# A change to a kernel

A Trainium2 kernel in raw Bass. Each change is traced through the code before it is run; then its result is given, and at the end why.

## The inputs

From the reference program:

~~~python
kernel_name = 'mk_conv_preact_d2_conv_nhwc128_1a83eb'
~~~

The reference program's inputs, by name, type and shape:

~~~text
x: float32 [4, 32, 128, 128]
L0_conv_norm1_w: float32 [1]
L0_conv_norm1_b: float32 [1]
L0_conv_Kcw: float32 [1, 32, 32, 17, 2]
L0_conv_Ksw: float32 [32, 1]
L0_conv_Qcw: float32 [1, 32, 32, 17, 2]
L0_conv_Qsw: float32 [32, 1]
L0_conv_Vcw: float32 [1, 32, 32, 17, 2]
L0_conv_Vsw: float32 [32, 1]
L0_conv_Pcw: float32 [32, 1, 64, 33, 2]
L0_conv_Psw: float32 [1, 32]
L0_conv_attn_w: float32 [1]
L0_conv_attn_b: float32 [1]
L0_conv_norm2_w: float32 [1]
L0_conv_norm2_b: float32 [1]
L0_conv_m0cw: float32 [1, 1, 64, 33, 2]
L0_conv_m0sw: float32 [1, 1]
L0_conv_m1cw: float32 [1, 1, 64, 33, 2]
L0_conv_m1sw: float32 [1, 1]
L0_conv_mon_w: float32 [1]
L0_conv_mon_b: float32 [1]
L1_conv_weight_real: float32 [32, 32, 128, 65]
L1_conv_weight_imag: float32 [32, 32, 128, 65]
~~~

## The kernel

This version passes the check below. Parts that the changes do not touch are left out, as marked.

~~~python
import math
import numpy as np
import concourse.bass as bass
from concourse import mybir
from contextlib import ExitStack
F32 = mybir.dt.float32
ALU = mybir.AluOpType
ACT = mybir.ActivationFunctionType
AX = mybir.AxisListType
NB, NT, NHD = 4, 32, 32
HH = WW = 128
NI = NB * NT
NG = 32
KW, KH = 33, 64
M2 = KW * KH
RW, RH = 17, 32
NUN = 3 * RW + 1
NCH = NUN // 4
GI = 8
NGRP = NI // GI
GPB = NT // GI
EPS = 1e-5
KWF = WW // 2 + 1
CB = 3
NBLK = KW // CB
MB = CB * KH
PB = 4
NCK = NHD // PB
# ... lines 29 to 34 stand in the diff
    n = np.arange(128)
    k = np.concatenate([np.arange(32), np.arange(-32, 0)])
    j = np.arange(KW)
    ph = 2 * np.pi * np.outer(n, k) / 128
    c["fh"] = np.concatenate([np.cos(ph), -np.sin(ph)], 1) / 128
    th = 2 * np.pi * np.outer(n, j) / 128
    c["fw1"] = np.stack([np.cos(th), -np.sin(th)], 2).reshape(128, -1) / 128
    c["fw2"] = np.stack([np.sin(th), np.cos(th)], 2).reshape(128, -1) / 128
    c["eh"] = np.concatenate([np.cos(ph).T, -np.sin(ph).T], 0)
    wt = np.where(j == 0, 1.0, 2.0)[:, None]
    c["cw"] = np.concatenate([wt * np.cos(th).T, -wt * np.sin(th).T], 0)
    c["ident"] = np.eye(128)
    c["ones"] = np.ones((128, 128))
    b = np.arange(128) // 32
    c["bmean"] = (b[:, None] == b[None, :]) / 32.0
    c["sel"] = (np.arange(128)[:, None] == 32 * np.arange(4)[None, :]) * 1.0
    c["gmean"] = (n[:, None] // 4 == n[None, :] // 4) / 4.0
    def sym(rows_in, rows_out):
        m = np.zeros((2, len(rows_in), 2, len(rows_out)))
        for a, ki in enumerate(rows_in):
            for o, ko in enumerate(rows_out):
                for s in (0, 1):
                    if ki == ko:
                        m[s, a, s, o] += 0.5
                    if ki == -ko:
                        m[s, a, s, o] += 0.5 if s == 0 else -0.5
        return m.reshape(2 * len(rows_in), 2 * len(rows_out))
    c["sym"] = sym(k, k)
    kr = np.concatenate([np.arange(16), np.arange(-16, 0)])
    c["symv"] = sym(kr, k)
    c["symr"] = sym(kr, kr)
    cm = np.zeros((NUN, RH))
    for f in range(3):
        cm[f * RW:f * RW + RW] = 64 * 2.0
        cm[f * RW] = 64 * np.where(kr == -16, 2.0, 1.0)
    cm = cm.reshape(NCH, 128).T
    c["cm"] = cm
    wg = np.zeros((128, KW))
    inside = (k >= -16) & (k < 16)
    for kw in range(KW):
        if kw == 0:
            w = np.where(np.abs(k) <= 16, 0.0, 1.0)
            wg[:, 0] = np.concatenate([w, np.where(k == -32, 0.0, w)])
        elif kw < 32:
            w = np.where(inside, 0.0, 2.0) if kw < RW else np.full(64, 2.0)
            wg[:, kw] = np.concatenate([w, w])
    c["wg"] = 64 * wg
    s = sym(k, k)
    r = list(k).index(-32)
    s[:, r] = 0
    s[:, 64 + r] = 0
    s[r, r] = 1
    c["ny"] = 64 * (s @ s.T)
    ka, kb = np.arange(65), np.arange(1, 64)
    c["qh"] = np.concatenate([np.cos(2 * np.pi * np.outer(n, ka) / 128), np.sin(2 * np.pi * np.outer(n, kb) / 128)], 1) / 128
    kf = np.arange(KWF)
    tf = 2 * np.pi * np.outer(n, kf) / 128
    cc, ss = np.cos(tf) / 128, np.sin(tf) / 128
    c["wa"] = np.concatenate([cc, -ss], 1)
    c["wb8"] = np.concatenate([-ss, -cc], 1)
    slot = np.concatenate([np.arange(64), -np.arange(1, 65)])
    ps = 2 * np.pi * np.outer(slot, n) / 128
    c["ec"] = np.cos(ps)
    c["es"] = -np.sin(ps)
    wf = np.where((kf == 0) | (kf == 64), 1.0, 2.0)[:, None]
    c["cf"] = np.concatenate([wf * np.cos(tf).T, -wf[1:64] * np.sin(tf).T[1:64]], 0)
    return {k2: np.ascontiguousarray(v, dtype=np.float32) for k2, v in c.items()}
def bc(ap, dim, n):
    v = ap.unsqueeze(dim)
    shape = list(v.shape)
    shape[dim] = n
    return v.broadcast_to(shape)
class Chain:
    def __init__(self, eng, sem):
        self.eng, self.sem, self.n = eng, sem, 0
    def link(self, ins):
        self.n += 1
        ins.then_inc(self.sem, 1)
        self.eng.wait_ge(self.sem, self.n)
class Root:
# ... lines 115 to 127 left out
def wait(eng, sem, value):
    if not (isinstance(value, int) and value <= 0):
        eng.wait_ge(sem, value)
# ... lines 131 to 134 left out
def build(nc, a, c, out):
# ... lines 136 to 143 left out
    mixd = dram("mixd", (NI, HH, WW))
    ys = dram("ys", (NI, 2 * KW, KH))
    x1s = dram("x1s", (NT, NB, HH, 2 * KWF))
    os_ = dram("os_", (NT, NB, HH, 2 * KWF))
# ... lines 148 to 150 left out
    def sems(name, n):
        return [sem(f"{name}_{i}") for i in range(n)]
    def sem(name):
        assert name not in names
        names.add(name)
        h = nc.alloc_semaphore(name=name)
        if name not in POOL_TRANSFERS:
            held.append(h)
        return h
# ... lines 160 to 167 left out
    with top:
# ... lines 169 to 193 left out
        xa = att.enter_context(nc.sbuf_tensor("xa", [128, HH * WW], F32))
# ... lines 195 to 197 left out
        with ExitStack() as p1:
            def sb(name, shape):
                return p1.enter_context(nc.sbuf_tensor(name, shape, F32))
# ... lines 201 to 230 left out
            s_x = sems("image_rows_loaded", 2)
            s_xd = sems("row_group_loaded", GPB)
            s_w = sem("weights_loaded")
# ... lines 234 to 237 left out
            s_xs = sems("spectrum_stored", 2)
# ... lines 239 to 258 left out
            def _(sp):
                for i in range(4):
                    n = HH * WW // 4
                    sp.dma_start(xa[:, i * n:(i + 1) * n], xf[:, i * n:(i + 1) * n]).then_inc(s_x[i // 2], 16)
                def load(b):
                    for u in range(GPB):
                        wait(sp, s_f1, GPB * b + u + 1 - GPB)
                        sp.dma_start(xd[:, u, :].rearrange("h (g w) -> h g w", g=GI),
                                     x[bass.ds((b * GPB + u) * GI, GI)].rearrange("g h w -> h g w")).then_inc(s_xd[u], 16)
# ... lines 268 to 275 left out
            def _(pool):
                def store(b):
                    for u in range(GPB):
                        g = GPB * b + u
                        pool.wait_ge(s_e2, g + 1)
                        pool.dma_start(xs[bass.ds(g * GI, GI)].rearrange("i m k -> m i k"),
# ... lines 282 to 286 left out
            def _(act):
                for n, t in kept:
                    act.dma_start(t[:, :], c[n]).then_inc(s_const, 16)
                for i, n in enumerate(SCALARS):
                    src = a["L0_conv_" + n]
                    act.dma_start(sc[:, i:i + 1], bass.AP(src.tensor, 0, [[0, 128], [1, 1]])).then_inc(s_const, 16)
                for t, n in ((symv, "symv"), (symr, "symr"), (cm, "cm")):
                    act.dma_start(t[:, :], c[n]).then_inc(s_w, 16)
                for i, n in enumerate(("Ksw", "Qsw", "Vsw", "Psw")):
                    src = a["L0_conv_" + n]
                    act.dma_start(hs[:, i:i + 1], bass.AP(src.tensor, 0, [[1, NHD], [1, 1]])).then_inc(s_w, 16)
                    act.dma_start(rows[:, i, :], bass.AP(src.tensor, 0, [[0, 128], [1, NHD]])).then_inc(s_w, 16)
                for i, n in enumerate(("Kcw", "Qcw", "Vcw")):
                    act.dma_start(kvq[:, i, :], a["L0_conv_" + n].rearrange("a n h w r -> (a n) (h w r)")).then_inc(s_w, 16)
                act.dma_start(praw[:, :, :, :], a["L0_conv_Pcw"].rearrange("n a h w r -> (n a) h w r")).then_inc(s_w, 16)
# ... lines 302 to 305 left out
                def copy_w(b, u):
# ... lines 307 to 309 left out
                    act.activation(xst[:, u % 2], f2[u % 2][:, :].rearrange("m (i k) -> m i k", i=GI),
                                   ACT.Copy).then_inc(s_e2, 1)
                def copy(b):
                    for u in range(GPB):
# ... lines 314 to 316 left out
                        act.activation(yb[:, u % 2], f1[u % 2][:, :].rearrange("w (i r k) -> w r i k", i=GI, r=2),
                                       ACT.Copy, scale=rt[:, 0, b:b + 1]).then_inc(s_dc, 1)
# ... lines 319 to 378 left out
            def _(dve):
# ... lines 380 to 396 left out
                ch.link(V.tensor_tensor(gs[:, 2, :], gs[:, 1, :], gs[:, 2, :], ALU.subtract))
# ... lines 398 to 404 left out
                dve.wait_ge(s_w, 16 * NW)
# ... lines 406 to 415 left out
                ch.link(V.tensor_scalar(tmpg[:, 0, :], tmpg[:, 0, :], v1("mean"), None, ALU.subtract))
# ... lines 417 to 426 left out
                ch.link(V.tensor_tensor(v1("beta"), scalar["norm1_b"], v1("beta"), ALU.subtract))
# ... lines 428 to 451 left out
                ch.link(V.tensor_tensor(t0, t0, t1, ALU.subtract))
                V.tensor_tensor(gg[:, RW:2 * RW], gr, t0, ALU.subtract)
# ... lines 454 to 460 left out
                ch.link(V.tensor_tensor(wt[:, 0], wt[:, 0], pr[:, 1], ALU.subtract))
# ... lines 462 to 464 left out
                V.tensor_tensor(vf[:, 0], wt[:, 1], wt[:, 0], ALU.subtract)
# ... lines 466 to 478 left out
        with ExitStack() as p2:
            def sb(name, shape):
                return p2.enter_context(nc.sbuf_tensor(name, shape, F32))
# ... lines 482 to 554 left out
            def _(act):
                act.wait_ge(s_xt, 16)
                act.activation(xt[:, RW:KW], xt[:, RW:KW], ACT.Copy, scale=v1("alpha")).then_inc(s_xh, 1)
                act.wait_ge(s_fac, 1)
                act.activation(xr[:, 1, 0:RW], xr[:, 0, 0:RW], ACT.Copy)
                act.activation(xr[:, 1, RW:2 * RW], xr[:, 0, 2 * RW:3 * RW], ACT.Copy, scale=-1.0)
                act.activation(xr[:, 1, 2 * RW:3 * RW], xr[:, 0, RW:2 * RW], ACT.Copy, scale=-1.0).then_inc(s_fac2, 1)
                def region(k):
                    for v in range(2):
                        i = 2 * k + v
                        act.wait_ge(s_r, i + 1)
                        act.activation(xrm[:, v, k, :], tp[v][:, 0:NI], ACT.Copy).then_inc(s_rc, 1)
                def gram_copies(kw):
                    act.wait_ge(s_t, kw + 1)
                    wait(act, s_gr, kw - 1)
                    act.activation(xg[:, kw % 2, 0, :], tg[kw % 2][:, 0:NI], ACT.Copy).then_inc(s_tc, 1)
                    if kw < KW - 1:
                        act.activation(xg[:, kw % 2, 1, :], tg[kw % 2][:, 0:NI], ACT.Copy, scale=wg[:, kw:kw + 1]).then_inc(s_tw, 1)
                    else:
                        act.wait_ge(s_ny, 1)
                        act.activation(xg[:, kw % 2, 1, :], pny[:, 0:NI], ACT.Copy).then_inc(s_tw, 1)
# ... lines 576 to 585 left out
                act.activation(npt[:, :, :], pt[:, :, :], ACT.Copy, scale=-1.0).then_inc(s_ex, 1)
# ... lines 587 to 636 left out
            def _(dve):
# ... lines 638 to 664 left out
                V.tensor_tensor(sco[:, :, :], sco[:, :, :], bc(mx[:, :], 2, NT), ALU.subtract).then_inc(s_mx, 1)
# ... lines 666 to 684 left out
        with ExitStack() as p3:
            def sb(name, shape):
                return p3.enter_context(nc.sbuf_tensor(name, shape, F32))
# ... lines 688 to 697 left out
            s_blk = sems("block_loaded", 2)
# ... lines 699 to 703 left out
            s_ms = sems("mixed_images_stored", 2)
            s_sq = sem("squares_summed")
            s_c3 = sem("p3_vector_steps")
            NMX = HH * WW // 512
# ... lines 708 to 717 left out
            def _(sp):
                def load(blk, u, turn):
                    wait(sp, s_qu, NCK * (blk - 1))
                    for j in range(PB):
                        n = NCK * 3 * MB
                        sp.dma_start(wb[32 * j:32 * j + 32, u].rearrange("p k r m -> p (k r m)"),
                                     bass.AP(wv.tensor, (blk + j * NBLK) * n, [[0, 32], [1, n]])).then_inc(s_blk[u], 16)
                        for r in range(3):
                            sp.dma_start(xb[32 * j:32 * j + 32, u, r],
                                         bass.AP(xns.tensor, r * M2 + blk * MB, [[3 * M2, NT], [NT * 3 * M2, NB], [1, MB]])).then_inc(s_blk[u], 16)
                blocks(sp, load)
            @block.gpsimd
            def _(pool):
                mo = mixd.rearrange("i h w -> i (h w)")
                with pool.Fori(0, NMX // 2) as i:
                    for u in range(2):
                        t = 2 * i + u
                        pool.wait_ge(s_mc, t + 1)
                        pool.dma_start(mo[:, bass.ds(t * 512, 512)], ms[:, u]).then_inc(s_ms[u], 16)
# ... lines 737 to 749 left out
            def _(act):
                def mixed(t, u, turn):
# ... lines 752 to 756 left out
                    act.activation(sq[:, :], ms[:, u], ACT.Square,
                                   accum_out=ssq[:, bass.ds(t, 1)]).then_inc(s_sq, 1)
                def block_copy(blk, u):
                    act.wait_ge(s_qu, NCK * (blk + 1))
                    act.activation(pa[:, bass.ds(blk * CB, CB)].rearrange("p w r h -> p r w h"),
                                   acc[u][:, :, :].rearrange("p r (w h) -> p r w h", w=CB), ACT.Copy).then_inc(s_ac, 1)
# ... lines 763 to 765 left out
            def _(pe):
                def mix(t, u, turn):
                    wait(pe, s_mc, t - 1)
                    nc.tensor.matmul(pm[u][:, :], mt[:, :], xa[:, bass.ds(t * 512, 512)], start=True, stop=True).then_inc(s_mm, 1)
# ... lines 770 to 786 left out
            def _(dve):
# ... lines 788 to 797 left out
                ch.link(V.tensor_scalar(v1("mixsq"), v1("mixsq"), 1.0 / (HH * WW), None, ALU.mult))
        att.close()
        yall = keep("yall", [128, NI, WW])
# ... lines 801 to 805 left out
        def complex_product(ch, V, dst, w, src, t):
# ... lines 807 to 810 left out
            ch.link(V.tensor_tensor(dst[:, :, 0], dst[:, :, 0], t, ALU.subtract))
# ... lines 812 to 834 left out
        def to_rows_copy(act, ps, s_tr, s_trc):
            for q in range(0, 2 * KW, 4):
                n = min(4, 2 * KW - q)
                act.wait_ge(s_tr, q // 4 + 1)
                act.activation(tt[:, q:q + n, :], ps[(q // 4) % 2][:, 0:128 * n].rearrange("p (j i) -> p j i", j=n), ACT.Copy).then_inc(s_trc, 1)
# ... lines 840 to 844 left out
        with ExitStack() as p4:
            def sb(name, shape):
                return p4.enter_context(nc.sbuf_tensor(name, shape, F32))
# ... lines 848 to 879 left out
            def _(sp):
                sp.dma_start(xt4, xs.rearrange("i m k -> i (m k)")).then_inc(s_ld, 16)
                src = a["L0_conv_m0cw"]
                sp.dma_start(mraw.rearrange("p h w r -> p (h w r)"), bass.AP(src.tensor, 0, [[0, 128], [1, 2 * M2]])).then_inc(s_mr, 16)
# ... lines 884 to 912 left out
            def _(dve):
# ... lines 914 to 932 left out
                ch.link(V.tensor_tensor(var, e2, e1, ALU.subtract))
# ... lines 934 to 936 left out
                ch.link(V.tensor_tensor(var, var, t, ALU.subtract))
# ... lines 938 to 961 left out
                ch.link(V.tensor_tensor(zp[DC], zp[DC], t, ALU.subtract))
# ... lines 963 to 970 left out
        def lagged(b, u, k, body, *args):
            if k > u:
                if not (isinstance(b, int) and b == 0):
                    body(b - 1, u - k + GPB, *args)
            else:
                body(b, u - k, *args)
        def inverse_h(pe, b, u, ts, pz, s_ts, s_s1, s_z):
# ... lines 978 to 980 left out
            for i in range(GI):
                m = nc.tensor.matmul(pz[:, 128 * i:128 * i + 128], ts[:, u % 2, :, i], eh[:, :], start=True, stop=True)
            m.then_inc(s_s1, 1)
        def inverse_w(pe, b, u, zs, pi, s_z, s_s2, s_add):
# ... lines 985 to 987 left out
            for i in range(GI):
                m = nc.tensor.matmul(pi[:, 128 * i:128 * i + 128], zs[:, u % 2, i, :], cw[:, :], start=True, stop=True)
            m.then_inc(s_s2, 1)
        with ExitStack() as p5:
            def sb(name, shape):
                return p5.enter_context(nc.sbuf_tensor(name, shape, F32))
# ... lines 994 to 1004 left out
            pz = pb("pz5", [2 * KW, GI * 128])
            pi = pb("pi5", [128, GI * 128])
# ... lines 1007 to 1009 left out
            s_mg = sems("p5_mixed_loaded", GPB)
# ... lines 1011 to 1013 left out
            s_yd = sems("hidden_kept", 2)
            s_f1, s_e1, s_f2, s_e2, s_yo = sem("p5_h_transform_done"), sem("p5_h_transform_copied"), sem("p5_w_transform_done"), sem("p5_w_transform_copied"), sems("hidden_spectrum_stored", GPB)
# ... lines 1016 to 1019 left out
            def _(sp):
                def load(b):
                    for u in range(GPB):
                        g = GPB * b + u
                        wait(sp, s_m5, g + 1 - GPB)
                        sp.dma_start(mg[:, u], mixr[:, bass.ds(g * GI, GI), :]).then_inc(s_mg[u], 16)
                per_batch(sp, load)
            @block.gpsimd
            def _(pool):
                def stage(b, u):
                    g = GPB * b + u
                    wait(pool, s_s1, g - 1)
                    nc.gpsimd.tensor_copy(ts[:, u % 2], tt[:, :, bass.ds(g * GI, GI)]).then_inc(s_ts, 1)
                def keep_hidden(b, u):
                    g = GPB * b + u
                    pool.wait_ge(s_y, g + 1)
                    pool.dma_start(yall[:, bass.ds(g * GI, GI), :], yst[:, u % 2]).then_inc(s_yd[u % 2], 16)
                def store(b, u):
                    g = GPB * b + u
                    pool.wait_ge(s_e2, g + 1)
                    pool.dma_start(ys[bass.ds(g * GI, GI)].rearrange("i m k -> m i k"), yo[:, u]).then_inc(s_yo[u], 16)
                def body(b):
                    for u in range(GPB):
                        lagged(b, u, 0, stage)
                        lagged(b, u, 1, keep_hidden)
                        lagged(b, u, 2, store)
# ... lines 1046 to 1054 left out
            def _(pe):
# ... lines 1056 to 1069 left out
                def body(b):
                    for u in range(GPB):
                        lagged(b, u, 0, lambda c_, v: inverse_h(pe, c_, v, ts, pz, s_ts, s_s1, s_z))
                        lagged(b, u, 1, forward_h)
                        lagged(b, u, 0, lambda c_, v: inverse_w(pe, c_, v, zs, pi, s_z, s_s2, s_add))
                        lagged(b, u, 1, forward_w)
# ... lines 1076 to 1081 left out
            def _(act):
                def rows_back(b, u):
# ... lines 1084 to 1086 left out
                    act.activation(zs[:, u % 2], pz[:, :].rearrange("m (i h) -> m i h", i=GI), ACT.Copy).then_inc(s_z, 1)
                def forward_copy(b, u):
# ... lines 1089 to 1091 left out
                    act.activation(yf[:, u % 2], pf[:, :].rearrange("w (i r k) -> w r i k", i=GI, r=2), ACT.Copy).then_inc(s_e1, 1)
# ... lines 1093 to 1101 left out
                def body(b):
                    for u in range(GPB):
                        lagged(b, u, 0, rows_back)
                        lagged(b, u, 1, forward_copy)
                        lagged(b, u, 0, gelu)
# ... lines 1107 to 1109 left out
            def _(dve):
                V = nc.vector
                def scale(b, u):
# ... lines 1113 to 1115 left out
                    V.tensor_tensor(pre[:, u % 2], mg[:, u], bc(c1b[:, bass.ds(g * GI, GI)], 2, WW), ALU.mult).then_inc(s_m5, 1)
                def add(b, u):
                    g = GPB * b + u
                    dve.wait_ge(s_s2, g + 1)
                    dve.wait_ge(s_m5, g + 1)
                    V.tensor_tensor(pre[:, u % 2], pre[:, u % 2], pi[:, :].rearrange("h (i w) -> h i w", i=GI), ALU.add).then_inc(s_add, 1)
                def sum_squares(b, u):
                    g = GPB * b + u
                    dve.wait_ge(s_sqd, g + 1)
                    V.reduce_sum(ysq[:, bass.ds(g * GI, GI)], sq[:, u % 2], axis=AX.X).then_inc(s_rd, 1)
# ... lines 1126 to 1130 left out
                def body(b):
                    for u in range(GPB):
                        lagged(b, u, 0, scale)
                        lagged(b, u, 1, sum_squares)
                        lagged(b, u, 0, add)
                        lagged(b, u, 1, copy_out)
# ... lines 1137 to 1141 left out
                ch.link(V.tensor_scalar(v1("ysq"), pq[:, 0:1], 1.0 / (HH * WW), None, ALU.mult))
        with ExitStack() as p6:
            def sb(name, shape):
                return p6.enter_context(nc.sbuf_tensor(name, shape, F32))
# ... lines 1146 to 1171 left out
            def _(sp):
                sp.dma_start(flat[:, 0:2 * M2], ys.rearrange("i m k -> i (m k)")).then_inc(s_ld, 16)
                src = a["L0_conv_m1cw"]
                sp.dma_start(mraw.rearrange("p h w r -> p (h w r)"), bass.AP(src.tensor, 0, [[0, 128], [1, 2 * M2]])).then_inc(s_ld, 16)
# ... lines 1176 to 1192 left out
            def _(dve):
# ... lines 1194 to 1225 left out
                ch.link(V.tensor_tensor(t, v1("ysq"), t, ALU.subtract))
# ... lines 1227 to 1238 left out
                ch.link(V.tensor_tensor(zp[DC], zp[DC], t, ALU.subtract))
                mulv(ch, V, t, v1("g"), v1("mu"))
                ch.link(V.tensor_tensor(zp[DC], zp[DC], t, ALU.subtract))
# ... lines 1242 to 1251 left out
        with ExitStack() as p7:
            def sb(name, shape):
                return p7.enter_context(nc.sbuf_tensor(name, shape, F32))
# ... lines 1255 to 1261 left out
            pz = pb("pz7", [2 * KW, GI * 128])
            pi = pb("pi7", [128, GI * 128])
            pf = pb("pf7", [128, GI * 128])
            s_qh = sem("p7_matrix_loaded")
            s_mg = sems("p7_images_loaded", 2)
# ... lines 1267 to 1269 left out
            s_add, s_k = sem("layer0_output_ready"), sems("layer0_output_kept", 2)
# ... lines 1271 to 1275 left out
            def _(sp):
                sp.dma_start(qh[:, :], c["qh"]).then_inc(s_qh, 16)
                def load(b, u):
                    g = GPB * b + u
                    wait(sp, s_q7, g - 1)
                    sp.dma_start(mg[:, u % 2], mixr[:, bass.ds(g * GI, GI), :]).then_inc(s_mg[u % 2], 16)
                    sp.dma_start(xg[:, u % 2], xr7[:, bass.ds(g * GI, GI), :]).then_inc(s_mg[u % 2], 16)
# ... lines 1283 to 1287 left out
            def _(pool):
                V = nc.gpsimd
                def scale(b, u):
                    g = GPB * b + u
                    pool.wait_ge(s_mg[u % 2], 32 * (nth(b, u) + 1))
                    V.tensor_tensor(mg[:, u % 2], mg[:, u % 2], bc(c2b[:, bass.ds(g * GI, GI)], 2, WW), ALU.mult).then_inc(s_m7, 1)
                def keep_output(b, u):
                    g = GPB * b + u
                    pool.wait_ge(s_add, g + 1)
                    pool.dma_start(yall[:, bass.ds(g * GI, GI), :], xn[:, u % 2]).then_inc(s_k[u % 2], 16)
                def body(b):
                    for u in range(GPB):
                        lagged(b, u, 0, scale)
                        lagged(b, u, 1, keep_output)
# ... lines 1302 to 1306 left out
            def _(pe):
# ... lines 1308 to 1315 left out
                def body(b):
                    for u in range(GPB):
                        lagged(b, u, 0, lambda c_, v: inverse_h(pe, c_, v, ts, pz, s_ts, s_s1, s_z))
                        lagged(b, u, 1, forward_h)
                        lagged(b, u, 0, lambda c_, v: inverse_w(pe, c_, v, zs, pi, s_z, s_s2, s_add))
# ... lines 1321 to 1323 left out
            def _(act):
                def stage(b, u):
                    g = GPB * b + u
                    wait(act, s_s1, g - 1)
                    act.activation(ts[:, u % 2], tt[:, :, bass.ds(g * GI, GI)], ACT.Copy).then_inc(s_ts, 1)
                def rows_back(b, u):
# ... lines 1330 to 1332 left out
                    act.activation(zs[:, u % 2], pz[:, :].rearrange("m (i h) -> m i h", i=GI), ACT.Copy).then_inc(s_z, 1)
                def forward_copy(b, u):
# ... lines 1335 to 1337 left out
                    act.activation(y1[:, bass.ds(g * GI, GI), 0:65], v[:, :, 0:65], ACT.Copy)
                    act.activation(y1[:, bass.ds(g * GI, GI), 66:129], v[:, :, 65:128], ACT.Copy).then_inc(s_e1, 1)
                    act.wait_ge(s_e1, g + 1)
                    wait(act, s_sq7, g)
                    act.activation(sq7[:, 0], y1[:, bass.ds(g * GI, GI), 0:64], ACT.Square, accum_out=en8[:, 0, bass.ds(g, 1)])
                    act.activation(sq7[:, 1, :, 0:63], y1[:, bass.ds(g * GI, GI), 66:129], ACT.Square, accum_out=en8[:, 1, bass.ds(g, 1)]).then_inc(s_sq7, 1)
                def body(b):
                    for u in range(GPB):
                        lagged(b, u, 1, rows_back)
                        lagged(b, u, 0, stage)
                        lagged(b, u, 2, forward_copy)
# ... lines 1349 to 1354 left out
            def _(dve):
                V = nc.vector
                V.memset(y1[:, :, 65:130:64], 0.0)
                def hidden(b, u):
# ... lines 1359 to 1362 left out
                    V.tensor_tensor(xn[:, u % 2], yall[:, bass.ds(g * GI, GI), :], bc(c1b[:, bass.ds(g * GI, GI)], 2, WW), ALU.mult).then_inc(s_h7, 1)
# ... lines 1364 to 1370 left out
                    V.tensor_tensor(xn[:, u % 2], xn[:, u % 2], pi[:, :].rearrange("h (i w) -> h i w", i=GI), ALU.add).then_inc(s_add, 1)
# ... lines 1372 to 1375 left out
        with ExitStack() as p8:
            def sb(name, shape):
                return p8.enter_context(nc.sbuf_tensor(name, shape, F32))
# ... lines 1379 to 1392 left out
            s_ws = sems("weight_slab_loaded", 3)
            wsl0 = tt[:, :, :].rearrange("p j i -> p (j i)")[:, 0:NT * SM].rearrange("p (o m) -> p o m", o=NT)
            def load_weights(sp, dst, s, done):
                for p in range(2):
                    row0 = (64 if p == 0 else 0) + SL * s
                    for r, w in enumerate((a["L1_conv_weight_real"], a["L1_conv_weight_imag"])):
                        q = slice(64 * p + 32 * r, 64 * p + 32 * r + 32)
                        sp.dma_start(dst[q], bass.AP(w.tensor, row0 * KWF, [[NT * HH * KWF, NT], [HH * KWF, NT], [1, SM]])).then_inc(done, 16)
# ... lines 1401 to 1403 left out
            s_w8, s_p8, s_st8 = sem("p8_w_transform_done"), sem("p8_spectrum_copied"), sems("layer1_spectrum_stored", 2)
            block = p8.enter_context(nc.Block())
            @block.sync
            def _(sp):
# ... lines 1408 to 1410 left out
                def store(b):
                    for u in range(GPB):
                        g = GPB * b + u
                        sp.wait_ge(s_p8, g + 1)
                        sp.dma_start(x1s[u * GI:(u + 1) * GI, bass.ds(b, 1)].rearrange("i b s w -> s (i b) w"), xst[:, u % 2]).then_inc(s_st8[u % 2], 16)
# ... lines 1416 to 1437 left out
            def _(act):
                root.serve(act, nc.scalar, gs[:, 2, :])
                act.wait_ge(s_rt8, 1)
                def norm(b):
                    for u in range(GPB):
                        g = GPB * b + u
                        wait(act, s_w8, g - 1)
                        for at, first, row in ((0, 0, 2), (64, 1, 2), (128, 65, 2), (192, 66, 4)):
                            m = act.activation(yg[:, u % 2, :, at:at + 64], y1[:, bass.ds(g * GI, GI), first:first + 64], ACT.Copy, scale=gs[:, row, b:b + 1])
# ... lines 1447 to 1452 left out
            def _(dve):
# ... lines 1454 to 1462 left out
                ch.link(V.tensor_tensor(mo[:, 1, :], mo[:, 1, :], en2[:, :, 0], ALU.subtract))
# ... lines 1464 to 1468 left out
                ch.link(V.tensor_tensor(gs[:, 2, :], gs[:, 1, :], gs[:, 2, :], ALU.subtract))
# ... lines 1470 to 1486 left out
        with ExitStack() as p9:
            def sb(name, shape):
                return p9.enter_context(nc.sbuf_tensor(name, shape, F32))
# ... lines 1490 to 1497 left out
            s_xl, s_os = sems("spectrum_slab_loaded", 2), sems("mixed_slab_stored", 2)
# ... lines 1499 to 1509 left out
            def _(sp):
                def load(s, n):
                    u = n % 2
                    wait(sp, s_ms, s - 1)
                    for p in range(2):
                        slot0 = SL * s if p == 0 else HH - SL - SL * s
                        sp.dma_start(xsl[u][64 * p:64 * p + 32, p].rearrange("i b s r w -> i b (s r w)"),
                                     bass.AP(x1s.tensor, slot0 * 2 * KWF, [[NB * HH * 2 * KWF, NT], [HH * 2 * KWF, NB], [1, 2 * SM]])).then_inc(s_xl[u], 16)
# ... lines 1518 to 1539 left out
            @block.tensor
            def _(pe):
                pe.wait_ge(s_free, 2)
                def mix(s, n, wturn):
                    u = n % 2
                    pe.wait_ge(s_ws[n % 3], 64 * (wturn + 1))
                    pe.wait_ge(s_sw, s + 1)
                    pe.wait_ge(s_ng, s + 1)
                    pe.wait_ge(s_oc, s + 1)
                    for kw in range(KWF):
                        for q in range(SL):
                            v = xsl[u][:, 0, 0, q, 0, kw:kw + 1]
                            mov = bass.AP(v.tensor, v.offset, [list(v.ap[0]), [NB * 2 * SM + (SL - 1 - 2 * q) * 2 * KWF, 2],
                                                               [2 * SM, NB], [KWF, 2]])
                            m = nc.tensor.matmul(po[u][32 * q:32 * q + 32, 16 * kw:16 * kw + 16],
                                                 wsl[n % 3][:, :, q * KWF + KWF - 1 - kw], mov, start=True, stop=True)
                    m.then_inc(s_ms, 1)
                slabs(pe, mix)
            @block.vector
            def _(dve):
                V = nc.vector
                V.memset(xsl[0][0:64, 1], 0.0)
                V.memset(xsl[0][64:128, 0], 0.0).then_inc(s_free, 1)
                V.memset(osl[0][:, :, 0:1], 0.0).then_inc(s_oc, 1)
                V.memset(osl[1][:, :, 0:1], 0.0).then_inc(s_oc, 1)
                def negate(i, u):
                    dve.wait_ge(s_xl[u], 32 * (i + 1))
                    for p in range(2):
                        m = V.tensor_scalar(xsl[u][64 * p + 32:64 * p + 64, p, :, :, 1], xsl[u][64 * p:64 * p + 32, p, :, :, 0], -1.0, None, ALU.mult)
                    m.then_inc(s_ng, 1)
                def copy(i, u):
                    s = 2 * i + u
                    dve.wait_ge(s_ms, s + 1)
                    wait(dve, s_os[u], 16 * 8 * i)
                    v = po[u][:, 0:16 * KWF].rearrange("p (w c z) -> p z c w", w=KWF, z=2)
                    V.tensor_copy(osl[u][:, :, 0:KWF], v[:, 0])
                    V.tensor_copy(osl[u][:, :, KWF:2 * KWF - 1], v[:, 1, :, 1:KWF])
                    V.tensor_copy(osl[u][:, :, 2 * KWF - 1:2 * KWF], v[:, 1, :, 0:1]).then_inc(s_oc, 1)
                negate(0, 0)
                negate(0, 1)
                copy(0, 0)
                with dve.Fori(1, NSLAB // 2) as i:
                    negate(i, 0)
                    copy(i - 1, 1)
                    negate(i, 1)
                    copy(i, 0)
                copy(NSLAB // 2 - 1, 1)
            @block.scalar
            def _(act):
                def imaginary(i, u):
                    act.wait_ge(s_xl[u], 32 * (i + 1))
                    for p in range(2):
                        m = act.activation(xsl[u][64 * p + 32:64 * p + 64, p, :, :, 0], xsl[u][64 * p:64 * p + 32, p, :, :, 1], ACT.Copy)
                    m.then_inc(s_sw, 1)
                def store(i, u):
                    s = 2 * i + u
                    act.wait_ge(s_oc, s + 3)
                    for q in range(SL):
                        for p in range(2):
                            slot = SL * s + q if p == 0 else HH - 1 - SL * s - q
                            act.dma_start(bass.AP(os_.tensor, slot * 2 * KWF, [[NB * HH * 2 * KWF, NT], [HH * 2 * KWF, NB], [1, 2 * KWF]]),
                                          osl[u][32 * q:32 * q + 32, NB * p:NB * p + NB]).then_inc(s_os[u], 16)
                imaginary(0, 0)
                imaginary(0, 1)
                store(0, 0)
                with act.Fori(1, NSLAB // 2) as i:
                    imaginary(i, 0)
                    store(i - 1, 1)
                    imaginary(i, 1)
                    store(i, 0)
                store(NSLAB // 2 - 1, 1)
                for q in s_os:
                    act.wait_ge(q, 16 * 8 * NSLAB // 2)
        spec.close()
        with ExitStack() as p10:
            def sb(name, shape):
                return p10.enter_context(nc.sbuf_tensor(name, shape, F32))
            def pb(name, shape):
                return p10.enter_context(nc.psum_tensor(name, shape, F32))
            od = sb("od", [128, GPB, GI, 2 * KWF])
# ... lines 1620 to 1629 stand in the diff
            def _(sp):
                def load(b, u):
                    g = GPB * b + u
                    wait(sp, s_h, g + 1 - GPB)
                    sp.dma_start(od[:, u], os_[u * GI:(u + 1) * GI, bass.ds(b, 1)].rearrange("i b s w -> s (i b) w")).then_inc(s_od[u], 16)
                def store(b, u):
                    g = GPB * b + u
                    sp.wait_ge(s_fin, g + 1)
                    sp.dma_start(xo.rearrange("i h w -> h i w")[:, bass.ds(g * GI, GI), :], yall[:, bass.ds(g * GI, GI), :]).then_inc(s_st, 16)
                def body(b):
                    for u in range(GPB):
                        lagged(b, u, 0, load)
                        if isinstance(b, int) and u == 1:
                            for t, n in ((ec, "ec"), (es, "es"), (cf, "cf")):
                                sp.dma_start(t[:, :], c[n]).then_inc(s_cl, 16)
                        lagged(b, u, 3, store)
                per_batch(sp, body)
                for k in (3, 2, 1):
                    store(NB - 1, GPB - k)
                sp.wait_ge(s_st, 16 * NGRP)
            @block.tensor
            def _(pe):
                pe.wait_ge(s_cl, 48)
                def rows_back(b, u):
                    g = GPB * b + u
# ... lines 1655 to 1667 stand in the diff
                    m.then_inc(s_w, 1)
                def body(b):
                    for u in range(GPB):
                        lagged(b, u, 0, rows_back)
                        lagged(b, u, 1, pixels)
                per_batch(pe, body)
                pixels(NB - 1, GPB - 1)
            @block.scalar
            def _(act):
                def second(b, u):
                    g = GPB * b + u
                    act.wait_ge(s_od[u], 16 * (b + 1))
                    wait(act, s_h, g - 1)
                    act.activation(ob[:, u % 2, :, 0:1], od[:, u, :, 129:130], ACT.Copy)
                    act.activation(ob[:, u % 2, :, 1:65], od[:, u, :, 65:129], ACT.Copy)
                    act.activation(ob[:, u % 2, :, 65:128], od[:, u, :, 1:64], ACT.Copy, scale=-1.0).then_inc(s_ob, 1)
                def rows_copy(b, u):
# ... lines 1685 to 1691 stand in the diff
                        lagged(b, u, 1, rows_copy)
                per_batch(act, body)
                rows_copy(NB - 1, GPB - 1)
# ... lines 1695 to 1707 stand in the diff
def kernel(**inputs):
    import numpy as _np
    import concourse.bacc as _bacc
    from concourse import mybir as _mybir
    from concourse.bass_utils import run_bass_kernel_spmd as _run
    nc = _bacc.Bacc("TRN2", target_bir_lowering=False, num_devices=1)
    arrays, a, c = {}, {}, {}
    for name in _INS:
        v = _np.ascontiguousarray(inputs[name])
        arrays[f"in_{name}_dram"] = v
        a[name] = nc.dram_tensor(f"in_{name}_dram", v.shape, _mybir.dt.from_np(v.dtype), kind="ExternalInput").ap()
    for name, v in constants().items():
        arrays[f"const_{name}_dram"] = v
        c[name] = nc.dram_tensor(f"const_{name}_dram", v.shape, _mybir.dt.float32, kind="ExternalInput").ap()
    out = nc.dram_tensor("out_0_dram", (NB, NT, HH, WW), _mybir.dt.float32, kind="ExternalOutput").ap()
    build(nc, a, c, out)
    r = _run(nc, [arrays], core_ids=[0])
    return r.results[0]["out_0_dram"]
~~~

## The check

Each version is built for the chip and then run in the instruction-level simulator with its race detector on. The run must end, and the outputs must be finite and agree with the reference within bounds. A version can fail by a data race, a semaphore race, a deadlock, NaN or inf, wrong values, a read of memory that it has not written, or a refusal by the build. The simulator fills memory that was never written with NaN and refuses most reads of bytes that still belong to an earlier tile.

## Change 1, to the kernel above

~~~diff
--- before.py
+++ after.py
@@ -29,6 +29,7 @@
 SL = 4
 NSLAB = HH // 2 // SL
 SM = SL * KWF
+HB = HH // 2
 SCALARS = ["norm1_w", "norm1_b", "attn_w", "attn_b", "norm2_w", "norm2_b", "m0sw", "m1sw", "mon_w", "mon_b"]
 def constants():
     c = {}
@@ -1620,10 +1621,12 @@
             ob = sb("ob", [128, 2, GI, 128])
             zz = sb("zz", [128, 2, GI, 128])
             ec, es, cf = sb("ec", [128, 128]), sb("es", [128, 128]), sb("cf", [128, 128])
+            sn = sb("sn", [128, 2, GI, HH // 2 - 1])
             pz = [pb(f"pz10_{i}", [128, 1024]) for i in range(2)]
             pi = [pb(f"pi10_{i}", [128, 1024]) for i in range(2)]
             s_cl = sem("p10_matrices_loaded")
-            s_od, s_ob, s_h, s_hc = sems("p10_spectra_loaded", GPB), sem("p10_second_parts_ready"), sem("p10_rows_done"), sem("p10_rows_copied")
+            s_od, s_ob, s_h, s_hc = sems("p10_spectra_loaded", GPB), sem("p10_second_parts_ready"), sem("p10_rows_done"), sem("p10_halves_joined")
+            s_sn, s_ev = sem("p10_sine_parts_copied"), sem("p10_own_rows_copied")
             s_w, s_fin, s_st = sem("p10_pixels_done"), sem("output_ready"), sem("output_stored")
             block = p10.enter_context(nc.Block())
             @block.sync
@@ -1655,13 +1658,15 @@
                     pe.wait_ge(s_od[u], 16 * (b + 1))
                     pe.wait_ge(s_ob, g + 1)
                     wait(pe, s_hc, g - 1)
+                    wait(pe, s_ev, g - 1)
                     for j in range(GI):
-                        nc.tensor.matmul(pz[u % 2][:, 128 * j:128 * j + 128], od[:, u, j, 0:128], ec[:, :], start=True, stop=False)
-                        m = nc.tensor.matmul(pz[u % 2][:, 128 * j:128 * j + 128], ob[:, u % 2, j, :], es[:, :], start=False, stop=True)
+                        nc.tensor.matmul(pz[u % 2][:, 128 * j:128 * j + HB + 1], od[:, u, j, 0:128], ec[:, 0:HB + 1], start=True, stop=True)
+                        m = nc.tensor.matmul(pz[u % 2][:, 128 * j + HB + 1:128 * j + 128], ob[:, u % 2, j, :], es[:, 1:HB], start=True, stop=True)
                     m.then_inc(s_h, 1)
                 def pixels(b, u):
                     g = GPB * b + u
                     pe.wait_ge(s_hc, g + 1)
+                    pe.wait_ge(s_ev, g + 1)
                     wait(pe, s_fin, g - 1)
                     for j in range(GI):
                         m = nc.tensor.matmul(pi[u % 2][:, 128 * j:128 * j + 128], zz[:, u % 2, j, :], cf[:, :], start=True, stop=True)
@@ -1685,7 +1690,10 @@
                     g = GPB * b + u
                     act.wait_ge(s_h, g + 1)
                     wait(act, s_w, g - 1)
-                    act.activation(zz[:, u % 2], pz[u % 2][:, :].rearrange("k (j e) -> k j e", j=GI), ACT.Copy).then_inc(s_hc, 1)
+                    v = pz[u % 2][:, :].rearrange("k (j e) -> k j e", j=GI)
+                    wait(act, s_hc, g - 1)
+                    act.activation(sn[:, u % 2], v[:, :, HB + 1:HH], ACT.Copy).then_inc(s_sn, 1)
+                    act.activation(zz[:, u % 2, :, 0:HB + 1:HB], v[:, :, 0:HB + 1:HB], ACT.Copy).then_inc(s_ev, 1)
                 def body(b):
                     for u in range(GPB):
                         lagged(b, u, 0, second)
@@ -1695,13 +1703,26 @@
             @block.vector
             def _(dve):
                 V = nc.vector
+                def join(b, u):
+                    g = GPB * b + u
+                    dve.wait_ge(s_sn, g + 1)
+                    wait(dve, s_w, g - 1)
+                    v = pz[u % 2][:, :].rearrange("k (j e) -> k j e", j=GI)[:, :, 1:HB]
+                    last = zz[:, u % 2, 0, HH - 1:HH]
+                    back = bass.AP(last.tensor, last.offset, [list(last.ap[0]), [128, GI], [-1, HB - 1]])
+                    V.tensor_tensor(zz[:, u % 2, :, 1:HB], v, sn[:, u % 2], ALU.add)
+                    V.tensor_tensor(back, v, sn[:, u % 2], ALU.subtract).then_inc(s_hc, 1)
+                def add(b, u):
+                    g = GPB * b + u
+                    dve.wait_ge(s_w, g + 1)
+                    y = yall[:, bass.ds(g * GI, GI), :]
+                    V.tensor_tensor(y, y, pi[u % 2][:, :].rearrange("h (i w) -> h i w", i=GI), ALU.add).then_inc(s_fin, 1)
                 def body(b):
                     for u in range(GPB):
-                        g = GPB * b + u
-                        dve.wait_ge(s_w, g + 1)
-                        y = yall[:, bass.ds(g * GI, GI), :]
-                        V.tensor_tensor(y, y, pi[u % 2][:, :].rearrange("h (i w) -> h i w", i=GI), ALU.add).then_inc(s_fin, 1)
+                        lagged(b, u, 0, join)
+                        lagged(b, u, 1, add)
                 per_batch(dve, body)
+                add(NB - 1, GPB - 1)
 _INS = ["x"] + ["L0_conv_" + n for n in (
     "norm1_w", "norm1_b", "Kcw", "Ksw", "Qcw", "Qsw", "Vcw", "Vsw", "Pcw", "Psw", "attn_w", "attn_b",
     "norm2_w", "norm2_b", "m0cw", "m0sw", "m1cw", "m1sw", "mon_w", "mon_b")] + ["L1_conv_weight_real", "L1_conv_weight_imag"]
~~~

### Trace

1. Hunks in order.
- Hunk 1 adds `HB = 64`.
- Hunk 2 adds SBUF `sn` [128, 2, 8, 63], renames `s_hc`, and adds semaphores `s_sn` and `s_ev`.
- Hunk 3 (PE): `rows_back` waits on `s_ev` and writes `pz` columns 0..64 and 65..127 of each 128-column block as two separate groups. `pixels` also waits on `s_ev`.
- Hunk 4 (ACT): `rows_copy` waits on `s_hc`, copies `pz` columns 65..127 into `sn` (increments `s_sn`), then copies columns 0 and 64 into `zz` (increments `s_ev`).
- Hunk 5 (DVE): a new `join` reads `pz` columns 1..63 and `sn`, writes `zz`, and increments `s_hc`. `add` now lags by one group and has a tail call.

2. Is the arithmetic right? `ec = cos(ps)` and `es = -sin(ps)`, with `ps = 2π·slot·n/128`. The old result for column n is A(n) + B(n), with A = od·ec and B = ob·es. A is even under n → 128−n, B is odd, and B(0) = B(64) = 0 up to rounding.
- The first matmul writes A(0..64): 65 columns against `ec[:, 0:65]`.
- The second writes B(1..63) into columns 65..127: 63 columns against `es[:, 1:64]`.
- `zz[..., 1:HB]` = A(n) + B(n).
- `back` starts at column 127 with step −1 and count 63, covering 127..65. Element k, with n = k+1, lands at 128−n with the value A(n) − B(n).
- `0:65:64` supplies columns 0 and 64.
All 128 columns of `zz` are written with the intended values.

3. Is `back` inside the row? It keeps dim 0 of `last`. The later dims are [128, 8] and [−1, 63]. The lowest offset is slot base + 65 and the highest is slot base + 7·128 + 127 = 1023. The access stays inside slot `u % 2`.

4. Do two `start=True` groups in one bank spoil each other? Each block of 128 columns lies within one 512-column bank. The Trainium skill page "PSUM — Partial Sum Buffer" states that a first matmul clears written-bits but leaves data. Every matmul here has `start=True, stop=True` and nothing accumulates, so earlier columns keep their values.

5. Operands and space. `join` has one PSUM input (`v`) and one SBUF input (`sn`), both fp32, on the vector engine, with shapes [128, 8, 63] on all three operands. `sn` adds 2·8·63·4 = 4032 bytes per partition. The full p10 total cannot be formed from the printed lines. PSUM is unchanged at four tiles of two banks. `sn[:, u % 2]` is written by ACT before `s_sn` reaches g+1, which `join` waits for.

6. Do the counts give a deadlock? GPB = 4 and NGRP = 16. `per_batch` is left out. The PE order is R0, R1, P0, R2, P1, …, R15, P14, P15. The ACT order is S0, S1, C0, S2, C1, …, C15. The DVE order is J0, J1, A0, J2, A1, …, J15, A14, A15.
- J0 needs `s_sn ≥ 1` from C0, which needs `s_h ≥ 1` from R0.
- J1 needs C1, which needs R1. S2 comes before C1 on ACT and needs `s_h ≥ 1`. R1 has waits of value 0, which are skipped.
- P0 needs `s_hc ≥ 1` and `s_ev ≥ 1`, from J0 and C0. A0 follows P0.
- R2 needs S2, J0 and C0. C2 needs R2, `s_w ≥ 1` and `s_hc ≥ 1`. J2 comes after A0 and needs C2 and P0.
- Middle, g = 8: P8 needs J8, C8 and `s_fin ≥ 7` (A6, issued before J8). J9 needs C9, which needs R9, and R9 comes before P8 on PE and needs only J7, C7 and S9.
- Last: P15 needs J15, C15 and A13. A15 then raises `s_fin` to 16.
No cycle appears, and each new semaphore has a single incrementing instruction per group.

7. Are buffer reuses guarded?
- `pz` slot reuse: R(g) waits `s_hc ≥ g−1` and `s_ev ≥ g−1`. These mean J(g−2) and the last ACT read of group g−2 have finished.
- `sn` slot reuse: C(g) waits `s_hc ≥ g−1`, so J(g−2) is done.
- `zz` slot reuse: both C(g) and J(g) wait `s_w ≥ g−1`, so P(g−2) is done.
- P(g) waits for both writers of `zz`. ACT writes columns 0 and 64, and DVE writes 1..63 and 65..127, so their bytes are disjoint.
- `pi` reuse keeps `wait(pe, s_fin, g - 1)`.
These SBUF and PE-side edges all close.

8. Are ACT and DVE kept apart on `pz[u % 2]`? Take g = 0. ACT issues the `sn` copy with `.then_inc(s_sn, 1)` and straight after it the copy `zz[:, u % 2, :, 0:HB + 1:HB]` from `v[:, :, 0:HB + 1:HB]`. That second copy reads columns 0 and 64 of all eight blocks of `pz[0]`, which means both banks on all 128 partitions.
`join(0)` waits only on `dve.wait_ge(s_sn, 1)` and on `wait(dve, s_w, -1)`, which is skipped. It then reads columns 1..63 of the same eight blocks, again both banks and all four quadrants. `s_sn` reaches 1 when the first ACT copy completes, which is about when the second one runs.
DVE never waits on `s_ev`. ACT's wait on `s_hc ≥ g−1` covers only J(g−2). For a middle group, g = 8, `s_w ≥ 7` implies P6, and through it `s_ev ≥ 7`, which covers C6 and not C8. For g = 15 the same gap remains. No printed line orders the second ACT read with the two DVE reads.

9. Do disjoint columns and read-only access excuse this? The PSUM page says they do not. A ScalarE read and a VectorE read on one bank and quadrant raise the collision error even at disjoint columns, and colliding readers mostly get wrong data. Its rule is to guard by bank and quadrant, not by address. Before the change only ACT read `pz`, so the pair is new. The overlap is short, since the ACT copy moves 16 elements per partition. It is still unordered in every group from g = 0 on.

10. Remaining neighbours. The two DVE instructions in `join` write disjoint columns and read nothing the other writes. `add` reads `pi`, whose banks differ from those of `pz`. PE writing `pz[1]` while `pz[0]` is read uses other banks. The ACT `second` copies do not touch PSUM. The removed ACT copy carried the `s_hc` increment, which `join` now supplies once per group.

11. Weighing. Values, written coverage, semaphore counts and slot reuse all hold. One fault remains, first met at group 0 of p10: the ACT read of `pz` columns 0 and 64 and the DVE read of columns 1..63 share banks and quadrants with no semaphore between them. The Trainium skill does not say whether the simulator's detector flags a read against a read in one bank, which leaves some chance of a pass. The forecast is a PSUM bank conflict reported as a data race.

Verdict before the run: it fails with a data race (chance of passing: 30 in 100).

### Result

The version failed with a data race.

~~~text
PsumBankConflict: PSUM bank conflict (core 0): DVE READ(pz10_0) and the earlier Activation READ(pz10_0) both use PSUM bank 0, partitions 0-31, and nothing orders them: the earlier instruction is Activation instruction #722 and engine DVE is only synchronized with Activation instructions through #721.
Prior Instruction I-8856 : ACT Activation out=[dt.float32@zz_set:[[2048, 128], [64, 16]]] in=[dt.float32@pz10_0_set:[[1024, 128], [64, 16]], 0, 1, 0] func=ActivationFunctionType.Copy  update:S[p10_own_rows_copied]++1
Current Instruction I-8952 : DVE TensorTensor wait:S[p10_sine_parts_copied]>=1 out=[dt.float32@zz_set+1:[[2048, 128], [128, 8], [1, 63]]] in=[dt.float32@pz10_0_set+1:[[1024, 128], [128, 8], [1, 63]], dt.float32@sn_set:[[1008, 128], [1, 504]]] op=AluOpType.add 
~~~

## Trying a fix

Step 8 found this: Activation #722 is the copy of columns 0 and 64 from `pz10_0`, raising `s_ev`; DVE instruction I-8952 is `join`'s add, whose `s_sn` wait reaches only #721. `join` must also wait for `s_ev`.

~~~diff
--- before.py
+++ after.py
@@ -1707,4 +1707,5 @@
                     g = GPB * b + u
                     dve.wait_ge(s_sn, g + 1)
+                    dve.wait_ge(s_ev, g + 1)
                     wait(dve, s_w, g - 1)
                     v = pz[u % 2][:, :].rearrange("k (j e) -> k j e", j=GI)[:, :, 1:HB]
~~~

Both ACT reads of group g now finish before either DVE read starts, and ACT's `s_hc` wait orders `join` before the slot's next ACT reads. The added wait needs only C(g), which never needs J(g), so no deadlock cycle appears. Space and values stay as they were. The remaining risk is a fault that the first one hid, such as the reversed write through `back` or a later phase step. Chance of passing: 92 in 100.

The patched version passed the check.

The run confirms that waiting for `s_ev` in `join` cures the fault; it was not run on a chip. Both ACT reads of a group now end before either DVE read, and the one overlap given up is the one that raised the conflict. The `s_sn` wait, and the PE waits on `s_ev`, are now likely implied by other waits. No other printed place needs mending.

## Why change 1 failed

The Trainium skill page "PSUM — Partial Sum Buffer" gives the deciding rule: accesses by two engines must be ordered per bank and 32-partition quadrant, even for two reads at disjoint columns. Before the change only ACT read `pz` in p10, and `s_h` and `s_hc` ordered those reads with the PE writes.

On a chip (not run) an overlap raises the collision error, and colliding reads mostly return wrong data.

The trace in hindsight. Step 8 decided it and holds, and step 9 supplied the bank-and-quadrant rule. The run settles the doubt in step 11: the detector flags a read against a read. The message confirms the 16 elements of step 9 and, with 1008 elements per `sn` row, the 4032 bytes of step 5. The patched version keeps the arithmetic of steps 2 to 4. Step 6, and the skipped wait in step 8, rested on the left-out `per_batch`. Step 5 left the space total unformed, and the build accepted it.

To carry over. When a change lets a second engine access a PSUM tile, check that semaphores order its access after the first engine's last earlier access to that bank and quadrant, and before that engine's next one. Disjoint columns and read-only access do not excuse the pair.
